# A change to a kernel

A Trainium2 kernel in raw Bass. Each change is traced through the code before it is run; then its result is given, and at the end why.

## The inputs

From the reference program:

~~~python
kernel_name = 'mk_lm_tower_d1_tok_ids4096_r4_e9ab71'
~~~

The reference program's inputs, by name, type and shape:

~~~text
x: int32 [16, 1024]
L0_tok_wte: float32 [1025, 64]
L0_tok_w1: float32 [1024, 64]
L0_tok_b1: float32 [64]
L0_tok_w2: float32 [64, 1024]
L0_tok_b2: float32 [1024]
L0_ffn_W: float32 [1024, 1024]
L0_ffn_bias: float32 [1024]
L0_ffn_A: float32 [16, 16, 1024]
L0_ffn_Bf: float32 [16, 1024, 16]
L0_ffn_coeffs: float32 [16]
L0_ffn_scales: float32 [16]
~~~

## The kernel

This version passes the check below. Parts that the changes do not touch are left out, as marked.

~~~python
import numpy as np
import concourse.bass as bass
from concourse import mybir
from concourse.alu_op_type import AluOpType as ALU
from contextlib import ExitStack
F32 = mybir.dt.float32
F32R = mybir.dt.float32r
I32 = mybir.dt.int32
U32 = mybir.dt.uint32
ACT = mybir.ActivationFunctionType
AX = mybir.AxisListType
P = 128
NSEQ, T, L = 16, 1024, 1024
E = 64
J = 16
VOCAB = 1024
NT = T // P
NE, R = 16, 16
ER = NE * R
KC = L // P
HALF = T // 2
EPS = 1e-5
GAP = 112.0
TOPK = 6
PAD = J
SPAN = PAD + T
XW = 32
NX = 8
def ge(eng, sem, count):
    if not isinstance(count, int) or count > 0:
        eng.wait_ge(sem, count)
def wait_alone(eng, sem, count, passed):
    eng.wait_ge(sem, count)
    if not isinstance(count, int):
        eng.sem_inc(passed, 1)
def tower_kernel(nc, ids, wte, w1, b1, w2, b2, wT, bias, aT, bfT, coeffs, scales,
                 ident, dft, idft, acf, lags, out, force_general=False):
    ctx = ExitStack()
    with ctx:
        def sb(name, shape, dt=F32):
            return ctx.enter_context(nc.sbuf_tensor(name, shape, dt))
        def ps(name, shape):
            return ctx.enter_context(nc.psum_tensor(name, shape, F32))
        def sem(name):
            return ctx.enter_context(nc.semaphore(name))
        xbar_twice = nc.dram_tensor("xbar_twice", (2 * L,), F32, kind="Internal").ap()
# ... lines 47 to 70 left out
        et_hh = [sb(f"et_hh{p}", [P, SPAN + 8], F32R) for p in range(2)]
        hT = [sb(f"hT{p}", [P, T]) for p in range(2)]
        u_hi = [sb(f"u_hi{p}", [P, T], F32R) for p in range(2)]
        u_lo = [sb(f"u_lo{p}", [P, T], F32R) for p in range(2)]
        xT = [sb(f"xT{p}", [P, NT // 2 * P], F32R) for p in range(2)]
        a_sb = [sb(f"a_sb{p}", [P, NT]) for p in range(2)]
# ... lines 77 to 114 left out
        b_hi, b_lo = w_hi[E:E + 1, :], w_lo[E:E + 1, :]
        bias_hi, bias_lo = u_hi[1][0:1, :], u_lo[1][0:1, :]
        g_hi, g_lo = u_hi[1][96:97, :], u_lo[1][96:97, :]
        def hankel(c):
            tile = (P * c + 512) > L
            return lagged[tile][:, P * c - 512 * tile:P * c - 512 * tile + 512]
# ... lines 121 to 126 left out
        def tiles_of(seq, odd_tiles):
            return seq.rearrange("p (j two n) -> p j two n", two=2, n=P)[:, :, odd_tiles, :]
        def pair_bank(bank, odd_tiles):
            return bank[E * odd_tiles:E * odd_tiles + E, :].rearrange("p (j n) -> p j n", n=P)
        def y_view(hh):
            return (mix_ps, sum_ps)[hh][:, 0:4 * (E + 3)].rearrange("p (j two n) -> p j two n", j=2, two=2)
        def in_pairs(rows):
            if len(rows.shape) == 2:
                return rows.rearrange("p (two j) -> p j two", two=2)
            return rows.rearrange("p (two j) n -> p j two n", two=2)
# ... lines 137 to 139 left out
        wT_in = [sem(f"wT_in{n}") for n in range(KC // 2)]
        zeros_set = sem("zeros_set")
        pads_hi = sem("pads_hi")
        pads_set = sem("pads_set")
        odd_sum_set = sem("odd_sum_set")
        shift_hi_set = sem("shift_hi_set")
        shift_set = sem("shift_set")
        pad_conv_done = sem("pad_conv_done")
        pad_conv_kept = sem("pad_conv_kept")
        w2_sum = sem("w2_sum")
        w2_mean = sem("w2_mean")
        w2_centred = sem("w2_centred")
        w2T_done = sem("w2T_done")
        w2T_kept = sem("w2T_kept")
        ones_set = sem("ones_set")
        blocks_zeroed = sem("blocks_zeroed")
        blocks_set = sem("blocks_set")
        hbar_set = sem("hbar_set")
        mom_done = sem("mom_done")
        mom_kept = sem("mom_kept")
        xbar_step = sem("xbar_step")
        xbar_stored = sem("xbar_stored")
        xa_done = sem("xa_done")
        xa_kept = sem("xa_kept")
        g_done = sem("g_done")
        base_hi_set = sem("base_hi_set")
        base_lo_set = sem("base_lo_set")
        g_hi_set = sem("g_hi_set")
        g_lo_set = sem("g_lo_set")
        row0_in, rows_in = sem("row0_in"), sem("rows_in")
        acf_done = sem("acf_done")
        acf_kept = sem("acf_kept")
        idx_ready = sem("idx_ready")
        rows_gathered = [sem(f"rows_gathered{p}") for p in range(2)]
        et_done = sem("et_done")
        et_hi_kept = sem("et_hi_kept")
        et_lo_kept = sem("et_lo_kept")
        et_top_kept = sem("et_top_kept")
        et_back_kept = sem("et_back_kept")
        conv_done = sem("conv_done")
        odd_kept = sem("odd_kept")
        shifts_added = sem("shifts_added")
        tanh_done = sem("tanh_done")
        h_done = sem("h_done")
        h_ready = sem("h_ready")
        h_saved = sem("h_saved")
        y_done = sem("y_done")
        prod_ready = sem("prod_ready")
        quad_ready = sem("quad_ready")
        var_ready = sem("var_ready")
        cert_step = sem("cert_step")
        scal_step = sem("scal_step")
        u_ready = sem("u_ready")
        x_step = sem("x_step")
        x_ready = sem("x_ready")
        h_hi_kept = sem("h_hi_kept")
        h_lo_kept = sem("h_lo_kept")
        ut_done = sem("ut_done")
        hi_kept = sem("hi_kept")
        lo_kept = sem("lo_kept")
        xt_done = sem("xt_done")
        xt_kept = sem("xt_kept")
        o_done = sem("o_done")
        oa_kept = sem("oa_kept")
        ov_kept = sem("ov_kept")
        stored = [sem(f"stored{q}") for q in range(4)]
        v_dve = sem("v_dve")
        v_pool = sem("v_pool")
        flag_set = sem("flag_set")
        g_pe, g_dve, g_act, g_pool = sem("g_pe"), sem("g_dve"), sem("g_act"), sem("g_pool")
        g_link = sem("g_link")
        pool_passed, sp_passed, dve_passed = (
            sem(f"{eng}_passed") for eng in ("pool", "sp", "dve"))
        g_table_in, g_stored = sem("g_table_in"), sem("g_stored")
        out_pairs = out.rearrange("s (q i p) o -> (s q) p i o", i=2, p=P)
        out_tiles = out.rearrange("s (i p) o -> (s i) p o", p=P)
        FIRST = 4
        def in_step(k, g, u):
            return isinstance(g, int) and 2 * g + u == k
        def steps(eng, step, after_step0, after_step1):
            for k in range(FIRST):
                step(k // 2, k % 2, True, k >= 1, k >= 2)
                if k == 0:
                    after_step0()
                if k == 1:
                    after_step1()
            with eng.Fori(FIRST // 2, NSEQ // 2) as g:
                step(g, 0, True, True, True)
                step(g, 1, True, True, True)
            for k in range(NSEQ, NSEQ + 2):
                step(k // 2, k % 2, False, k <= NSEQ, True)
        block = ctx.enter_context(nc.Block())
        @block.sync
        def _(sp):
            def load_wT(c):
                sp.dma_start(wT_sb[:, c:c + 2, :], wT[P * c:P * (c + 2), :].rearrange("(c p) n -> p c n", p=P)).then_inc(wT_in[c // 2], 16)
            def row_in(n, row):
                sp.dma_start(extra[n:n + 1, :].bitcast(F32), row.bitcast(F32)).then_inc(row0_in, 16)
            sp.dma_start(ids_sb[:, :], ids).then_inc(ids_in, 16)
            sp.dma_start(w2c[0:E, :], w2).then_inc(w2_in, 16)
            sp.dma_start(ident_sb[:, :], ident).then_inc(consts_in, 16)
            for half in range(2):
                sp.dma_start(w1_ld[E * half:E * half + E], w1.rearrange("(j e) n -> e j n", e=E)).then_inc(w1_in, 16)
            load_wT(0)
            sp.dma_start(aT_sb[:, :, :], aT.rearrange("(c p) n -> p c n", p=P)).then_inc(aT_in, 16)
            sp.wait_ge(rows_gathered[0], 16 * NT)
            for c in range(2, KC, 2):
                load_wT(c)
            sp.dma_start(bfT_sb[:, :, :], bfT.rearrange("(c p) n -> p c n", p=P)).then_inc(bfT_in, 16)
            sp.wait_ge(mom_kept, 5)
            for n in range(2):
                sp.dma_start(xbar_twice[L * n:L * (n + 1)].rearrange("(c p) -> c p", p=P), xbar_rows.bitcast(F32)).then_inc(xbar_stored, 16)
            sp.wait_ge(xbar_stored, 32)
            for n in range(2):
                width = L - P * n
# ... lines 255 to 265 left out
            for i in range(1, 4):
                sp.dma_start(extra[XW * i:XW * i + NX, :].bitcast(F32), extra[0:NX, :].bitcast(F32)).then_inc(rows_in, 16)
            def step(g, u, front, mid, back):
                if back:
                    c = 2 * (g - 1) + u
                    last = not front and not mid
                    for q in range(3 if last else 4):
                        sp.wait_ge(oa_kept, NT * c + 2 * q + 2)
# ... lines 274 to 295 left out
                        sp.wait_ge(used, count)
                        dst, rows = (table[:, 0, :], src) if n == 2 else (table, src.rearrange("(c p) n -> p c n", p=P))
                        sp.dma_start(dst, rows).then_inc(g_table_in, 16)
                        wait_alone(sp, g_table_in, 96 * t + 16 * n + 16, sp_passed)
                    sp.wait_ge(g_dve, 10 * t + 10)
                    sp.dma_start(out_tiles[bass.ds(t, 1)].rearrange("a p o -> (a p) o"), g_hT[:, :]).then_inc(g_stored, 16)
                    wait_alone(sp, g_stored, 16 * t + 16, sp_passed)
        @block.gpsimd
        def _(pool):
            def gather(s, p, uses):
                ge(pool, et_done, uses)
                pool.tensor_copy(idx_now[p][:, :], ids_sb[:, bass.ds(NT * s, NT)]).then_inc(idx_ready, 1)
                wait_alone(pool, idx_ready, s + 1, pool_passed)
            def gather_rows(p, i):
                pool.indirect_dma_start(
                    gathered[p][:, i, :], None, wte,
                    bass.IndirectOffsetOnAxis(ap=idx_now[p][:, i:i + 1].bitcast(U32), axis=0),
                ).then_inc(rows_gathered[p], 16)
            pool.memset(x_row[:, :, :, :].bitcast(F32), 0.0)
            pool.memset(minus_half[:, :], -0.5)
            pool.memset(g_ones[:, :], 1.0)
            pool.memset(cert_max[:, :], -3.0e38)
            pool.memset(h_row[:, :, E:E + 1], 2.0).then_inc(zeros_set, 1)
            pool.wait_ge(zeros_set, 1)
            pool.memset(x_row[:, :, :, 0:2].bitcast(F32), 1.0).then_inc(zeros_set, 1)
            pool.wait_ge(ids_in, 16)
            gather(0, 0, 0)
            for i in range(NT):
                gather_rows(0, i)
            def step(g, u, front, mid, back, last=False):
                a, b = 2 * g + u, 2 * g + u - 1
                more = front and not last
                if more:
                    gather(a + 1, 1 - u, a)
                    for i in range(NT if in_step(1, g, u) else 3):
                        gather_rows(1 - u, i)
                if mid:
                    pb = 1 - u
                    wait_alone(pool, var_ready, b + 1, pool_passed)
                    pool.tensor_scalar(var_eps[:, :], var[:, :], 1.0, EPS, ALU.mult, ALU.add).then_inc(scal_step, 1)
                    wait_alone(pool, scal_step, 7 * b + 1, pool_passed)
                    pool.tensor_tensor(inv_std[:, :], var_eps[:, :], minus_half[:, :], ALU.pow).then_inc(scal_step, 1)
                    wait_alone(pool, scal_step, 7 * b + 2, pool_passed)
                    pool.tensor_scalar(a_sb[pb][:, :], inv_std[:, :], 1.0, None, ALU.add).then_inc(scal_step, 1)
                    wait_alone(pool, scal_step, 7 * b + 3, pool_passed)
                    pool.tensor_tensor(a_sq[:, :], a_sb[pb][:, :], a_sb[pb][:, :], ALU.mult).then_inc(scal_step, 1)
                    wait_alone(pool, scal_step, 7 * b + 4, pool_passed)
                    pool.tensor_tensor(var2[:, :], a_sq[:, :], var[:, :], ALU.mult).then_inc(scal_step, 1)
                    wait_alone(pool, scal_step, 7 * b + 5, pool_passed)
                    pool.tensor_scalar(var2_eps[:, :], var2[:, :], 1.0, EPS, ALU.mult, ALU.add).then_inc(scal_step, 1)
                    wait_alone(pool, scal_step, 7 * b + 6, pool_passed)
                    pool.tensor_tensor(beta[:, :], var2_eps[:, :], minus_half[:, :], ALU.pow).then_inc(scal_step, 1)
                    if in_step(1, g, u):
                        pool.wait_ge(g_done, 1)
                    pool.wait_ge(h_ready, b + 1)
                    pool.tensor_copy(h_all[:, bass.ds(NT * E * b, NT * E)].rearrange("p (i e) -> p i e", i=NT),
                                     h_row[:, :, 0:E]).then_inc(h_saved, 1)
                if more and not in_step(1, g, u):
                    for i in range(3, NT):
                        gather_rows(1 - u, i)
            for k in range(FIRST):
                step(k // 2, k % 2, True, k >= 1, k >= 2)
            with pool.Fori(FIRST // 2, NSEQ // 2 - 1) as g:
                step(g, 0, True, True, True)
                step(g, 1, True, True, True)
            for k in range(NSEQ - 2, NSEQ + 2):
                step(k // 2, k % 2, k < NSEQ, k <= NSEQ, True, last=k == NSEQ - 1)
            pool.wait_ge(v_dve, 1)
            pool.partition_all_reduce(verdict[:, 4:5], verdict[:, 3:4], P, bass.bass_isa.ReduceOp.max).then_inc(v_pool, 1)
            pool.wait_ge(flag_set, 1)
            need = pool.value_load(flag[0:1, 0:1], min_val=0, max_val=1)
            with pool.If(need != 0):
                with pool.Fori(0, NSEQ * NT) as t:
                    for n in range(2):
                        pool.wait_ge(g_dve, 10 * t + (2, 7)[n])
                        pool.tensor_tensor(g_row[:, 4 * n + 1:4 * n + 2], g_row[:, 4 * n:4 * n + 1],
                                           minus_half[:, 0:1], ALU.pow).then_inc(g_pool, 1)
        @block.scalar
        def _(act):
            act.dma_start(w2c[E:E + 1, :], b2).then_inc(w2_in, 16)
            for half in range(2):
                act.dma_start(b1_col[E * half:E * half + E, :], b1).then_inc(b1_in, 16)
            act.dma_start(pad_col[:, :], wte[VOCAB:VOCAB + 1, :].rearrange("a e -> e a")).then_inc(pad_in, 16)
            act.dma_start(bias_row[:, :], bias).then_inc(bias_in, 16)
            act.dma_start(er_ld[:, 0:2], coeffs).then_inc(small_in, 16)
            act.dma_start(er_ld[:, 2:4], scales).then_inc(small_in, 16)
            act.wait_ge(b1_in, 32)
            nc.scalar.activation(hbar[0:E, :], b1_col[0:E, 0:1].to_broadcast([E, P]), ACT.Tanh).then_inc(hbar_set, 1)
            act.wait_ge(w2T_done, 1)
            for n, bank in enumerate((sum_ps, mix_ps)):
                nc.scalar.copy(w2cT[:, 4 * n:4 * n + 4, :],
                               bank[:, 0:4 * (E + 1)].rearrange("p (c n) -> p c n", c=4)).then_inc(w2T_kept, 1)
            act.wait_ge(w1_in, 32)
            nc.scalar.copy(shift_hi[:, :, :], w1_ld).then_inc(shift_hi_set, 1)
            nc.scalar.copy(w_hi[0:E + 1, :], w2c[:, :]).then_inc(base_hi_set, 1)
            act.wait_ge(bias_in, 16)
            nc.scalar.copy(bias_hi, bias_row[:, :]).then_inc(base_hi_set, 1)
            act.wait_ge(pad_conv_done, 1)
            nc.scalar.copy(odd[0:E, 0:1], conv_ps[0:E, 0:1]).then_inc(pad_conv_kept, 1)
            def tile_out(c, pc, i):
                q = i // 2
                if i % 2 == 0:
                    ge(act, stored[q], 16 * c)
                act.wait_ge(o_done, NT * c + i + 1)
                nc.scalar.activation(obuf[:, q, i % 2, 0:512], o_ps[:, 2 * (i % 2), :], ACT.Identity,
                                     bias=mean_sb[pc][:, i:i + 1], scale=a_sb[pc][:, i:i + 1]).then_inc(oa_kept, 1)
            def step(g, u, front, mid, back):
                a, b, c = 2 * g + u, 2 * g + u - 1, 2 * (g - 1) + u
                pb = 1 - u
                def keep_et_hi():
                    act.wait_ge(et_done, a + 1)
                    for odd_tiles in range(2):
                        nc.scalar.copy(tiles_of(et_hl[u][0:E, PAD:SPAN], odd_tiles),
                                       pair_bank(et_ps, odd_tiles)).then_inc(et_hi_kept, 1)
                def keep_et_back():
                    act.wait_ge(et_hi_kept, 2 * a + 2)
                    nc.scalar.copy(et_hh[u][E:P, PAD + 8:PAD + 8 + T], et_hl[u][0:E, PAD:SPAN].bitcast(F32)).then_inc(et_back_kept, 1)
                def keep_odd(hh):
                    act.wait_ge(conv_done, 2 * a + hh + 1)
                    ge(act, shifts_added, 2 * a + hh)
                    n = HALF - hh
                    nc.scalar.copy(odd[0:E, HALF * hh + 1:HALF * hh + 1 + n], conv_ps[E:P, 0:n]).then_inc(odd_kept, 1)
                def take_tanh(hh):
                    act.wait_ge(shifts_added, 2 * a + hh + 1)
                    rows = slice(E * hh, E * (hh + 1))
                    nc.scalar.activation(hT[u][rows, 0:HALF], hT[u][rows, 0:HALF], ACT.Tanh,
                                         bias=b1_col[rows, 0:1]).then_inc(tanh_done, 1)
                def keep_h_rows():
                    act.wait_ge(h_done, b + 1)
                    ge(act, h_saved, b)
                    nc.scalar.copy(in_pairs(h_row[:, :, 0:E]),
                                   sum_ps[:, :].rearrange("p (j two e) -> p j two e", two=2, e=E)).then_inc(h_ready, 1)
                if back:
                    tile_out(c, u, 0)
                if mid and not in_step(1, g, u):
                    keep_h_rows()
                if front:
# ... lines 433 to 439 left out
                if back:
                    tile_out(c, u, 2)
                    tile_out(c, u, 3)
                if mid:
                    act.wait_ge(tanh_done, 2 * b + 2)
                    nc.scalar.copy(u_hi[pb][0:E, 0:HALF], hT[pb][0:E, 0:HALF])
                    nc.scalar.copy(hT[pb][E:P, HALF:T].bitcast(F32R), hT[pb][E:P, 0:HALF])
                    nc.scalar.copy(u_hi[pb][0:E, HALF:T], hT[pb][E:P, 0:HALF]).then_inc(h_hi_kept, 1)
                if in_step(1, g, u):
                    act.wait_ge(row0_in, 16 * 5)
# ... lines 450 to 462 left out
                if front and not in_step(1, g, u):
                    keep_odd(1)
                if mid:
                    act.wait_ge(ut_done, b + 1)
                    for odd_tiles in range(2):
                        nc.scalar.copy(tiles_of(u_hi[pb][E:P, :], odd_tiles), pair_bank(sum_ps, odd_tiles)).then_inc(hi_kept, 1)
                    act.wait_ge(xt_done, b + 1)
                    nc.scalar.copy(xT[pb][:, :], et_ps[:, :]).then_inc(xt_kept, 1)
                if in_step(1, g, u):
                    keep_odd(1)
# ... lines 473 to 481 left out
            with act.If(need != 0):
                with act.Fori(0, NSEQ * NT) as t:
                    act.wait_ge(g_pe, 11 * t + 1)
                    nc.scalar.copy(g_hT[0:E + 1, 0:P], mix_ps[0:E + 1, 0:P]).then_inc(g_act, 1)
                    act.wait_ge(g_pe, 11 * t + 3)
                    nc.scalar.copy(hT[1][:, :], o_ps[:, 2:4, :].rearrange("p a n -> p (a n)")).then_inc(g_act, 1)
                    act.wait_ge(g_pe, 11 * t + 4)
                    spec = gathered[0][:, :, :].rearrange("p i n -> p (i n)")
# ... lines 490 to 495 left out
                    act.wait_ge(g_pe, 11 * t + 6)
                    nc.scalar.copy(hT[1][:, :], o_ps[:, 2:4, :].rearrange("p a n -> p (a n)")).then_inc(g_act, 1)
                    act.wait_ge(g_pe, 11 * t + 7)
                    nc.scalar.copy(gathered[1][:, :, :].rearrange("p i n -> p (i n)"),
                                   o_ps[:, 0:2, :].rearrange("p a n -> p (a n)")).then_inc(g_act, 1)
                    act.wait_ge(g_pe, 11 * t + 9)
                    nc.scalar.copy(hT[1][:, :], o_ps[:, 2:4, :].rearrange("p a n -> p (a n)")).then_inc(g_act, 1)
        @block.vector
        def _(dve):
# ... lines 505 to 510 left out
            dve.wait_ge(w2_mean, 1)
            nc.vector.tensor_scalar(w2c[:, :], w2c[:, :], w2mean[:, 0:1], None, ALU.subtract).then_inc(w2_centred, 1)
            dve.wait_ge(w1_in, 32)
            nc.vector.tensor_reduce(odd_sum[:, :], w1_ld[0:E].rearrange("p (j two) n -> p two n j", two=2)[:, 1], AX.X,
# ... lines 515 to 521 left out
            for p in range(2):
                nc.vector.tensor_tensor(et_hl[p][E:P, 0:PAD], pad_col[:, 0:1].to_broadcast([E, PAD]),
                                        et_hl[p][0:E, 0:PAD].bitcast(F32), ALU.subtract).then_inc(pads_set, 1)
            dve.wait_ge(mom_done, 1)
            nc.vector.tensor_copy(moments[:, E + 1:E + 2], w2mean[:, :])
# ... lines 527 to 531 left out
            for half in range(2):
                rows, js = slice(E * half, E * half + E), slice(J // 2 * half, J // 2 * (half + 1))
                nc.vector.tensor_tensor(shift_lo[rows, :, :], w1_ld[rows, js, :], shift_hi[rows, js, :].bitcast(F32),
                                        ALU.subtract).then_inc(shift_set, 1)
            dve.wait_ge(mom_done, 3)
            nc.vector.tensor_copy(last_moments[:, :], o_ps[:, 2, P + 1:P + 4])
# ... lines 538 to 551 left out
            def tile_out(c, pc, i):
                q = i // 2
                if i % 2 == 0:
                    ge(dve, stored[q], 16 * c)
                dve.wait_ge(o_done, NT * c + i + 1)
                nc.vector.tensor_scalar(obuf[:, q, i % 2, 512:L], o_ps[:, 2 * (i % 2) + 1, :], a_sb[pc][:, i:i + 1],
                                        mean_sb[pc][:, i:i + 1], ALU.mult, ALU.add).then_inc(ov_kept, 1)
            def keep_xbar_rows():
                dve.wait_ge(mom_done, 5)
                nc.vector.tensor_copy(xbar_rows, o_ps[0:KC, 2, 2 * P:3 * P]).then_inc(mom_kept, 1)
            def keep_xa():
                dve.wait_ge(small_in, 32)
                nc.vector.tensor_tensor(er_w[:, :], er_ld[:, 0:2], er_ld[:, 2:4], ALU.mult).then_inc(xa_kept, 1)
                dve.wait_ge(xa_done, 1)
                nc.vector.tensor_copy(xa_sb, sum_ps[0:E + 1, 0:ER]).then_inc(xa_kept, 1)
            def least_gap():
                dve.wait_ge(acf_done, 1)
                nc.vector.reduce_max(verdict[0:1, 1:2], o_ps[0:1, 2, :], AX.X).then_inc(acf_kept, 1)
                dve.wait_ge(acf_kept, 1)
                nc.vector.scalar_tensor_tensor(verdict[0:1, 2:3], o_ps[0:1, 3, 0:1], 1.0 - 1.0 / 512, verdict[0:1, 1:2],
                                               ALU.mult, ALU.subtract).then_inc(acf_kept, 1)
            def base_lo_halves():
                dve.wait_ge(base_hi_set, 2)
                nc.vector.tensor_tensor(w_lo[0:E + 1, :], w2c[:, :], w_hi[0:E + 1, :].bitcast(F32), ALU.subtract).then_inc(base_lo_set, 1)
                nc.vector.tensor_tensor(bias_lo, bias_row[:, :], bias_hi.bitcast(F32), ALU.subtract).then_inc(base_lo_set, 1)
            gw = o_ps[0:E, 0:2, :].rearrange("p a n -> p (a n)")
            gb = o_ps[E:E + 1, 0:2, :].rearrange("p a n -> p (a n)")
            def g_lo_halves():
                dve.wait_ge(row0_in, 16 * 5)
                dve.wait_ge(g_hi_set, 1)
                nc.vector.tensor_tensor(w_lo[E:P, :], gw, w_hi[E:P, :].bitcast(F32), ALU.subtract).then_inc(g_lo_set, 1)
                dve.wait_ge(g_hi_set, 2)
                nc.vector.tensor_tensor(g_lo, gb, g_hi.bitcast(F32), ALU.subtract).then_inc(g_lo_set, 1)
            def give_verdict():
                dve.wait_ge(v_pool, 1)
                nc.vector.scalar_tensor_tensor(verdict[0:1, 5:6], verdict[0:1, 0:1], 4.0 * L, verdict[0:1, 4:5], ALU.mult,
                                               ALU.add).then_inc(v_dve, 1)
                dve.wait_ge(v_dve, 2)
                nc.vector.tensor_scalar(verdict[0:1, 6:7], verdict[0:1, 2:3], 0.98, -2 * GAP * EPS, ALU.mult,
                                        ALU.add).then_inc(v_dve, 1)
                dve.wait_ge(v_dve, 3)
                nc.vector.tensor_tensor(verdict[0:1, 7:8], verdict[0:1, 5:6], verdict[0:1, 6:7], ALU.is_le).then_inc(v_dve, 1)
                dve.wait_ge(v_dve, 4)
                scale, shift = (0.0, 1.0) if force_general else (-1.0, 1.0)
                nc.vector.tensor_scalar(flag[:, :], verdict[0:1, 7:8], scale, shift, ALU.mult, ALU.add).then_inc(flag_set, 1)
            def step(g, u, front, mid, back):
                a, b, c = 2 * g + u, 2 * g + u - 1, 2 * (g - 1) + u
                pb = 1 - u
                if not front and not mid:
                    dve.wait_ge(cert_step, 3 * NSEQ)
                    nc.vector.reduce_max(verdict[:, 3:4], cert_max[:, :], AX.X).then_inc(v_dve, 1)
                def keep_et_lo():
                    for odd_tiles in range(2):
                        dve.wait_ge(et_hi_kept, 2 * a + odd_tiles + 1)
                        hi, lo = (tiles_of(et_hl[u][r:r + E, PAD:SPAN], odd_tiles) for r in (0, E))
                        nc.vector.tensor_tensor(lo, pair_bank(et_ps, odd_tiles), hi.bitcast(F32), ALU.subtract).then_inc(et_lo_kept, 1)
                def keep_et_top():
                    dve.wait_ge(et_hi_kept, 2 * a + 2)
                    nc.vector.tensor_copy(et_hh[u][0:E, PAD:SPAN], et_hl[u][0:E, PAD:SPAN].bitcast(F32)).then_inc(et_top_kept, 1)
                def add_shifts(hh):
                    dve.wait_ge(odd_kept, 2 * a + hh + 1)
                    cols = slice(HALF * hh, HALF * (hh + 1))
                    nc.vector.tensor_tensor(hT[u][E * hh:E * hh + E, 0:HALF], conv_ps[0:E, :], odd[0:E, cols],
                                            ALU.add).then_inc(shifts_added, 1)
                def variance(hh):
                    dve.wait_ge(h_ready, b + 1)
                    dve.wait_ge(y_done, 2 * b + hh + 1)
                    y, pairs = y_view(hh), slice(2 * hh, 2 * hh + 2)
                    products = prod[:, 4 * hh:4 * hh + 4, :].rearrange("p (j two) n -> p j two n", two=2)
                    nc.vector.tensor_tensor(products, y[:, :, :, 0:E + 1], in_pairs(h_row)[:, pairs], ALU.mult).then_inc(prod_ready, 1)
                    nc.vector.tensor_scalar(in_pairs(mean_sb[pb][:, :])[:, pairs], y[:, :, :, E + 1], last_moments[:, 1:2],
                                            None, ALU.add)
                    nc.vector.tensor_scalar(in_pairs(lin[:, :])[:, pairs], y[:, :, :, E + 2], last_moments[:, 2:3], None, ALU.add)
                    dve.wait_ge(prod_ready, 2 * b + hh + 1)
                    nc.vector.tensor_reduce(in_pairs(quad[:, :])[:, pairs], products, AX.X, ALU.add).then_inc(quad_ready, 1)
                def both(col):
                    return col[:, :].unsqueeze(2).to_broadcast([P, NT, 2])
                def scale_h():
                    dve.wait_ge(scal_step, 7 * b + 7)
                    nc.vector.tensor_tensor(bh_row, h_row[:, :, 0:E],
                                            beta[:, :].unsqueeze(2).to_broadcast([P, NT, E]), ALU.mult).then_inc(u_ready, 1)
                    nc.vector.reciprocal(inv_a[:, :], a_sb[pb][:, :]).then_inc(x_step, 1)
                    nc.vector.tensor_copy(x_row[:, :, :, 2:4], both(beta).unsqueeze(3).to_broadcast([P, NT, 2, 2])).then_inc(x_step, 1)
                    dve.wait_ge(x_step, 3 * b + 1)
                    nc.vector.tensor_copy(x_row[:, :, :, 5:7], both(inv_a).unsqueeze(3).to_broadcast([P, NT, 2, 2])).then_inc(x_step, 1)
                    dve.wait_ge(x_step, 3 * b + 2)
                    nc.vector.tensor_tensor(x_row[:, :, :, 4], both(beta), x_row[:, :, :, 2].bitcast(F32), ALU.subtract)
                    dve.wait_ge(x_step, 3 * b + 3)
                    nc.vector.tensor_tensor(x_row[:, :, :, 7], both(inv_a), x_row[:, :, :, 5].bitcast(F32),
                                            ALU.subtract).then_inc(x_ready, 1)
                if back:
                    tile_out(c, u, 0)
                if mid and not in_step(1, g, u):
                    variance(0)
                if front and (not back or in_step(1, g, u)):
                    keep_et_lo()
                if back:
                    tile_out(c, u, 1)
                if mid and in_step(1, g, u):
                    variance(0)
                if mid:
                    variance(1)
                    dve.wait_ge(quad_ready, 2 * b + 2)
                    nc.vector.tensor_scalar(var[:, :], quad[:, :], last_moments[:, 0:1], None, ALU.add).then_inc(var_ready, 1)
                if front and back:
                    keep_et_lo()
                if front:
                    keep_et_top()
                if in_step(0, g, u):
                    keep_xa()
                    keep_xbar_rows()
                    base_lo_halves()
                if back:
                    tile_out(c, u, 2)
                if back:
                    tile_out(c, u, 3)
                if mid:
                    dve.wait_ge(var_ready, b + 1)
                    nc.vector.tensor_scalar(cert[:, :], var[:, :], 2 * GAP + 4 * L, None, ALU.mult).then_inc(cert_step, 1)
                    dve.wait_ge(cert_step, 3 * b + 1)
                    nc.vector.scalar_tensor_tensor(cert[:, :], lin[:, :], -8.0 * L, cert[:, :], ALU.mult,
                                                   ALU.add).then_inc(cert_step, 1)
                    dve.wait_ge(cert_step, 3 * b + 2)
                    nc.vector.tensor_tensor(cert_max[:, :], cert_max[:, :], cert[:, :], ALU.max).then_inc(cert_step, 1)
                if mid:
                    dve.wait_ge(h_hi_kept, b + 1)
                    nc.vector.tensor_tensor(u_lo[pb][0:E, 0:HALF], hT[pb][0:E, 0:HALF], u_hi[pb][0:E, 0:HALF].bitcast(F32), ALU.subtract)
                    nc.vector.tensor_tensor(u_lo[pb][0:E, HALF:T], hT[pb][E:P, 0:HALF], hT[pb][E:P, HALF:T],
                                            ALU.subtract).then_inc(h_lo_kept, 1)
                if in_step(1, g, u):
                    g_lo_halves()
                    scale_h()
                if front:
                    add_shifts(0)
                if back:
                    tile_out(c, u, 4)
                if not front and not mid:
                    give_verdict()
                if back:
                    tile_out(c, u, 5)
                if mid and not in_step(1, g, u):
                    scale_h()
                if back and not front:
                    tile_out(c, u, 6)
                if front and not in_step(1, g, u):
                    add_shifts(1)
                if mid:
                    for odd_tiles in range(2):
                        dve.wait_ge(hi_kept, 2 * b + odd_tiles + 1)
                        nc.vector.tensor_tensor(tiles_of(u_lo[pb][E:P, :], odd_tiles), pair_bank(sum_ps, odd_tiles),
                                                tiles_of(u_hi[pb][E:P, :], odd_tiles).bitcast(F32), ALU.subtract).then_inc(lo_kept, 1)
                if in_step(1, g, u):
                    add_shifts(1)
                    least_gap()
                if back and front:
                    tile_out(c, u, 6)
                if back:
                    tile_out(c, u, 7)
            def after_step0():
                dve.wait_ge(xa_kept, 1)
                dve.wait_ge(xa_done, 2)
                for n in range(2):
                    nc.vector.tensor_scalar(xaT_sb[:, n, :], mix_ps[:, (E + 1) * n:(E + 1) * (n + 1)], er_w[:, n:n + 1],
                                            None, ALU.mult).then_inc(xa_kept, 1)
            steps(dve, step, after_step0, lambda: None)
            dve.wait_ge(flag_set, 1)
            need = dve.value_load(flag[0:1, 0:1], min_val=0, max_val=1)
            with dve.If(need != 0):
                ab0, ab1 = hT[0][:, :], hT[1][:, :]
                rows = u_rows[:, 0:L]
                spec_x, spec_w = (gathered[n][:, :, :].rearrange("p i n -> p (i n)") for n in range(2))
                left, right = (o_ps[:, n:n + 2, :].rearrange("p a n -> p (a n)") for n in (0, 2))
                lag_row = obuf[:, 0, 0, :]
                LINKS = 26
                with dve.Fori(0, NSEQ * NT) as t:
                    count = [0]
                    def link(ins):
                        count[0] += 1
                        ins.then_inc(g_link, 1)
                        wait_alone(dve, g_link, LINKS * t + count[0], dve_passed)
                    def variance_eps(src, col):
                        for n in range(2):
                            last = nc.vector.bn_stats(g_stats[:, 6 * n:6 * n + 6], src[:, 512 * n:512 * (n + 1)])
                        link(last)
                        link(nc.vector.bn_aggr(g_mv[:, :], g_stats[:, :]))
                        nc.vector.tensor_scalar(g_row[:, col:col + 1], g_mv[:, 1:2], EPS, None, ALU.add).then_inc(g_dve, 1)
# ... lines 738 to 743 left out
                    dve.wait_ge(g_pool, 2 * t + 1)
                    nc.vector.tensor_scalar(ab0, left, g_mv[:, 0:1], g_row[:, 1:2], ALU.subtract, ALU.mult).then_inc(g_dve, 1)
                    dve.wait_ge(g_pe, 11 * t + 5)
                    link(nc.vector.tensor_copy(ab0, right))
# ... lines 748 to 771 left out
                    nc.vector.tensor_tensor(ab0[:, 0:h_], ab0[:, 0:h_], left[:, 0:h_], ALU.add)
                    link(nc.vector.tensor_tensor(ab0[:, h_:L], ab0[:, h_:L], left[:, h_:L], ALU.subtract))
                    nc.vector.tensor_tensor(ab0[0:1, 0:P], xc[0:1, 0:P], wc[0:1, 0:P], ALU.mult)
                    nc.vector.tensor_tensor(ab0[0:1, h_:h_ + P], xs[0:1, 0:P], ws[0:1, 0:P], ALU.mult).then_inc(g_dve, 1)
# ... lines 776 to 778 left out
                    dve.wait_ge(g_pool, 2 * t + 2)
                    nc.vector.tensor_scalar(ab0, rows, g_mv[:, 0:1], g_row[:, 5:6], ALU.subtract, ALU.mult).then_inc(g_dve, 1)
                    dve.wait_ge(g_pe, 11 * t + 10)
                    for n in range(2):
# ... lines 783 to 790 left out
        def _(pe):
# ... lines 792 to 798 left out
            def weight_product(c, halves):
                if c % 2 == 0:
                    pe.wait_ge(wT_in[c // 2], 16)
                for n in halves:
                    mm(o_ps[0:E + 1, n, :], w2cT[:, c, :], wT_sb[:, c, 512 * n:512 * (n + 1)], start=(c == 0), stop=False)
            def xa_product(first, end):
                pe.wait_ge(aT_in, 16)
                for c in range(first, end):
                    last = mm(sum_ps[0:E + 1, 0:ER], w2cT[:, c, :], aT_sb[:, c, :], start=(c == 0), stop=(c == KC - 1))
                return last
            pe.wait_ge(w2T_kept, 2)
            for c in range(KC):
                last = mm(o_ps[0:E + 1, 2, 0:E + 1], w2cT[:, c, :], w2cT[:, c, :], start=(c == 0), stop=(c == KC - 1))
            last.then_inc(mom_done, 1)
            weight_product(0, (0,))
            pe.wait_ge(mom_kept, 1)
            pe.wait_ge(hbar_set, 1)
            pe.wait_ge(ones_set, 1)
            mm(o_ps[0:E + 1, 3, P:P + 1], moments[:, 0:E + 1], hbar[:, 0:1], start=True, stop=True).then_inc(mom_done, 1)
            weight_product(0, (1,))
            pe.wait_ge(mom_kept, 2)
            mm(o_ps[:, 2, P:P + 1], hbar[:, :], moments[:, E + 2:E + 3], start=True, stop=True)
            mm(o_ps[:, 2, P + 1:P + 4], hbar[E:E + 1, :], moments[E:E + 1, E:E + 3], start=True, stop=True).then_inc(mom_done, 1)
            tr(o_ps[:, 3, 0:E + 1], hbar[:, :], ident_sb[0:E + 1, 0:E + 1]).then_inc(mom_done, 1)
            pe.wait_ge(odd_sum_set, 1)
            pe.wait_ge(pad_in, 16)
            mm(conv_ps[0:E, 0:1], odd_sum[:, :], pad_col[:, :], start=True, stop=True).then_inc(pad_conv_done, 1)
            xa_product(0, KC // 2)
            def xbar_by_rows():
                pe.wait_ge(mom_kept, 4)
                tr(o_ps[0:KC, 2, 2 * P:3 * P], xbar_col[:, :], ident_sb[:, :]).then_inc(mom_done, 1)
            def xa_by_columns():
                pe.wait_ge(xa_kept, 2)
                for n in range(2):
                    last = tr(mix_ps[:, (E + 1) * n:(E + 1) * (n + 1)], xa_sb[:, P * n:P * (n + 1)], ident_sb[0:E + 1, 0:E + 1])
                last.then_inc(xa_done, 1)
            def low_rank_products():
                pe.wait_ge(bfT_in, 16)
                for e in range(2):
                    for n in range(2):
                        last = mm(o_ps[0:E + 1, n, :], xaT_sb[:, e, :], bfT_sb[:, e, 512 * n:512 * (n + 1)], start=False, stop=(e == 1))
                last.then_inc(g_done, 1)
            def xbar_correlation():
                pe.wait_ge(hankel_in, 32)
                pe.wait_ge(xbar_step, 2)
                for c in range(KC):
                    mm(o_ps[0:1, 2, :], xbar_col_r[:, c:c + 1], hankel(c), start=(c == 0), stop=(c == KC - 1))
                for c in range(KC):
                    last = mm(o_ps[0:1, 3, 0:1], xbar_col[:, c:c + 1], xbar_col[:, c:c + 1], start=(c == 0), stop=(c == KC - 1))
                last.then_inc(acf_done, 1)
            def step(g, u, front, mid, back):
                a, b, c = 2 * g + u, 2 * g + u - 1, 2 * (g - 1) + u
                pb = 1 - u
                def main_products(i):
                    cols = slice(P * i, P * (i + 1))
                    factors = ((u_hi[u][:, cols], w_hi), (u_lo[u][:, cols], w_hi), (u_hi[u][:, cols], w_lo))
                    for n in range(2):
                        for f, (lhsT, rhs) in enumerate(factors):
                            last = mm(o_ps[:, 2 * (i % 2) + n, :], lhsT, rhs[:, 512 * n:512 * (n + 1)],
                                      start=(i % 2 == 0 and f == 0), stop=(i % 2 == 1 and f == len(factors) - 1))
                    return last
                def even_tile(q):
                    if q == 0:
                        pe.wait_ge(h_hi_kept, c + 1)
                        pe.wait_ge(h_lo_kept, c + 1)
                        pe.wait_ge(hi_kept, 2 * c + 2)
                        pe.wait_ge(lo_kept, 2 * c + 2)
                        pe.wait_ge(xt_kept, c + 1)
                    ge(pe, oa_kept, NT * c + 2 * q - 1)
                    ge(pe, ov_kept, NT * c + 2 * q - 1)
                    main_products(2 * q)
                def four_rank_terms(q):
                    if q == 0 and in_step(2, g, u):
                        pe.wait_ge(rows_in, 48)
                        pe.wait_ge(acf_kept, 2)
                    ge(pe, oa_kept, NT * c + 2 * q)
                    ge(pe, ov_kept, NT * c + 2 * q)
                    for k in range(4):
                        rows = slice(XW * k, XW * k + NX)
                        ins = mm(o_ps[:, k, :], xT[u][rows, P * q:P * (q + 1)], extra[rows, 512 * (k % 2):512 * (k % 2 + 1)],
                                 start=(k >= 2), stop=(k < 2))
                        if k == 1:
                            ins.then_inc(o_done, 1)
                def odd_tile(q):
                    main_products(2 * q + 1).then_inc(o_done, 1)
                def transpose_scaled():
                    pe.wait_ge(u_ready, b + 1)
                    for j in range(NT // 2):
                        last = tr(sum_ps[:, P * j:P * (j + 1)], bh_row[:, 2 * j:2 * j + 2, :].rearrange("p i e -> p (i e)"),
                                  ident_sb[:, :])
                    last.then_inc(ut_done, 1)
                    pe.wait_ge(x_ready, b + 1)
                    ge(pe, et_lo_kept, 2 * (a + front))
                    for q in range(NT // 2):
                        last = tr(et_ps[:, P * q:P * (q + 1)],
                                  x_row[:, 2 * q:2 * q + 2, :, :].bitcast(F32).rearrange("p i d x -> p (i d x)"), ident_sb[:, :])
                    last.then_inc(xt_done, 1)
                def transpose_rows():
                    pe.wait_ge(rows_gathered[u], 16 * NT * (g + 1))
                    ge(pe, et_lo_kept, 2 * a)
                    ge(pe, xt_kept, a - 1)
                    for j in range(NT // 2):
                        last = tr(et_ps[:, P * j:P * (j + 1)],
                                  gathered[u][:, 2 * j:2 * j + 2, :].rearrange("p i e -> p (i e)"), ident_sb[:, :])
                    last.then_inc(et_done, 1)
                def transpose_h():
                    ge(pe, hi_kept, 2 * b)
                    ge(pe, lo_kept, 2 * b)
                    pe.wait_ge(tanh_done, 2 * b + 2)
                    for j in range(NT // 2):
                        last = tr(sum_ps[:, P * j:P * (j + 1)], hT[pb][:, P * j:P * (j + 1)], ident_sb[:, :])
                    last.then_inc(h_done, 1)
                def moments_of(hh):
                    if hh == 0 and in_step(1, g, u):
                        pe.wait_ge(xa_kept, 4)
                    if hh == 1:
                        pe.wait_ge(h_ready, b + 1)
                    bank, width = (mix_ps, sum_ps)[hh], 2 * (E + 3)
                    for n in range(2):
                        col = P * (2 * hh + n)
                        last = mm(bank[:, width * n:width * (n + 1)], hT[pb][:, col:col + P], moments_two[:, :], start=True, stop=True)
                    last.then_inc(y_done, 1)
                def conv_half(hh):
# ... lines 922 to 927 left out
                    ge(pe, shifts_added, 2 * a + hh)
                    col = PAD + HALF * hh
                    for m in range(J // 2):
                        mm(conv_ps[:, :], shift_hi[:, 2 * m:2 * m + 2, :], et_hl[u][:, col - 2 * m:col - 2 * m + HALF],
                           start=(m == 0), stop=False)
                    if hh == 0:
                        pe.wait_ge(et_top_kept, a + 1)
                        pe.wait_ge(et_back_kept, a + 1)
                    for m in range(J // 4):
                        last = mm(conv_ps[:, :], shift_lo[:, 2 * m:2 * m + 2, :], et_hh[u][:, col - 2 * m:col - 2 * m + HALF],
                                  start=False, stop=(m == J // 4 - 1))
                    last.then_inc(conv_done, 1)
# ... lines 940 to 964 left out
                if back:
                    even_tile(0)
                    four_rank_terms(0)
                if mid:
                    transpose_h()
                    moments_of(0)
                if front:
                    transpose_rows()
                if back:
                    odd_tile(0)
                if mid:
                    moments_of(1)
                if back:
# ... lines 978 to 989 left out
                if front:
                    conv_half(1)
                if mid:
                    transpose_scaled()
                if back and front:
# ... lines 995 to 998 left out
            def after_step1():
                pe.wait_ge(g_hi_set, 2)
                pe.wait_ge(g_lo_set, 2)
# ... lines 1002 to 1005 left out
            with pe.If(need != 0):
                ab0, ab1 = hT[0][:, :], hT[1][:, :]
                spec_w = gathered[1][:, :, :].rearrange("p i n -> p (i n)")
                left, right = (o_ps[:, n:n + 2, :].rearrange("p a n -> p (a n)") for n in (0, 2))
                table = obuf[:, :, :, :].rearrange("p a b n -> p (a b) n")
                def transpose_all():
                    for c in range(KC):
                        last = tr(right[:, P * c:P * (c + 1)], ab0[:, P * c:P * (c + 1)], ident_sb[:, :])
                    last.then_inc(g_pe, 1)
                def spectrum():
                    for m in range(KC):
                        for c in range(KC):
                            last = mm(left[:, P * m:P * (m + 1)], table[:, c, P * m:P * (m + 1)], ab1[:, P * c:P * (c + 1)],
                                      start=(c == 0), stop=(c == KC - 1))
                    last.then_inc(g_pe, 1)
                def rows_from(dst, lhsT):
                    for n in range(2):
                        for c in range(KC):
                            last = mm(dst[:, 512 * n:512 * (n + 1)], lhsT[:, P * c:P * (c + 1)], table[:, c, 512 * n:512 * (n + 1)],
                                      start=(c == 0), stop=(c == KC - 1))
                    last.then_inc(g_pe, 1)
# ... lines 1027 to 1067 left out
def kernel(**inputs):
# ... lines 1069 to 1081 left out
    arrays = {
# ... lines 1083 to 1093 left out
        "lags": np.tile(np.arange(L, dtype=np.float32), (P, 1)),
# ... lines 1095 to 1097 left out
    args = {n: nc.dram_tensor(f"in_{n}", v.shape, mybir.dt.from_np(v.dtype), kind="ExternalInput").ap()
            for n, v in arrays.items()}
    out = nc.dram_tensor("out", (NSEQ, T, L), F32, kind="ExternalOutput").ap()
# ... lines 1101 to 1104 left out
~~~

## The check

Each version is built for the chip and then run in the instruction-level simulator with its race detector on. The run must end, and the outputs must be finite and agree with the reference within bounds. A version can fail by a data race, a semaphore race, a deadlock, NaN or inf, wrong values, a read of memory that it has not written, or a refusal by the build. The simulator fills memory that was never written with NaN and refuses most reads of bytes that still belong to an earlier tile. The race detector takes semaphore waits and drains, with what follows from them, as order. Queue order serves between TensorE's matmuls and transposes, except in the row-tile case below; on another engine it does not order a compute instruction's write after an earlier compute instruction's read, whatever the distance. It also counts as data races, when nothing orders them, two engines on one PSUM bank and 32-partition quadrant, reads included; two matmuls from different row tiles of one tiling mode into one bank and quadrant; and two Pool instructions in which different Q7 cores both read or both write the same 16 partitions, the cores being counted from each operand's start partition. A wait on an engine's compute instruction covers its earlier compute instructions. Most reads of SBUF or PSUM bytes last written under another tensor's name are refused, padding included.

## Change 1, to the kernel above

~~~diff
--- before.py
+++ after.py
@@ -350,6 +350,11 @@
                     pool.wait_ge(h_ready, b + 1)
                     pool.tensor_copy(h_all[:, bass.ds(NT * E * b, NT * E)].rearrange("p (i e) -> p i e", i=NT),
                                      h_row[:, :, 0:E]).then_inc(h_saved, 1)
+                    wait_alone(pool, h_saved, b + 1, pool_passed)
+                    wait_alone(pool, h_hi_kept, b + 1, pool_passed)
+                    pool.tensor_tensor(u_lo[pb][0:E, 0:HALF], hT[pb][0:E, 0:HALF], u_hi[pb][0:E, 0:HALF].bitcast(F32), ALU.subtract)
+                    pool.tensor_tensor(u_lo[pb][0:E, HALF:T], hT[pb][E:P, 0:HALF], hT[pb][E:P, HALF:T],
+                                       ALU.subtract).then_inc(h_lo_kept, 1)
                 if more and not in_step(1, g, u):
                     for i in range(3, NT):
                         gather_rows(1 - u, i)
@@ -673,11 +678,6 @@
                                                    ALU.add).then_inc(cert_step, 1)
                     dve.wait_ge(cert_step, 3 * b + 2)
                     nc.vector.tensor_tensor(cert_max[:, :], cert_max[:, :], cert[:, :], ALU.max).then_inc(cert_step, 1)
-                if mid:
-                    dve.wait_ge(h_hi_kept, b + 1)
-                    nc.vector.tensor_tensor(u_lo[pb][0:E, 0:HALF], hT[pb][0:E, 0:HALF], u_hi[pb][0:E, 0:HALF].bitcast(F32), ALU.subtract)
-                    nc.vector.tensor_tensor(u_lo[pb][0:E, HALF:T], hT[pb][E:P, 0:HALF], hT[pb][E:P, HALF:T],
-                                            ALU.subtract).then_inc(h_lo_kept, 1)
                 if in_step(1, g, u):
                     g_lo_halves()
                     scale_h()
~~~

### Trace

1. Hunk 1 (Pool, `step`, inside `if mid`): after the copy into `h_all`, adds waits on `h_saved` b+1 and `h_hi_kept` b+1. Two `pool.tensor_tensor` subtractions then write `u_lo[pb][0:E, 0:HALF]` and `[0:E, HALF:T]` from `hT[pb]` and `u_hi[pb]`; the second increments `h_lo_kept`.
 Hunk 2 (DVE, `step`): removes the same two subtractions, their wait on `h_hi_kept` and their increment.

2. Operands. All are SBUF, so the PSUM ban on GpSimd does not apply. Each access spans 64 partitions by 512 columns. The first subtraction has every operand at partition 0. The second has both inputs at partition 64 and its output at 0. Dtypes are as on DVE. The arithmetic is unchanged.

3. Do the counts hold? `h_lo_kept` still rises once per b, so `pe.wait_ge(h_lo_kept, c + 1)` sees 1 after b=0, 2 after b=1 and 16 after b=15. Pool's `mid` runs for k=1 to 16, matching DVE's. The new semaphore waits name b+1 and each has one producer stream. The counts agree.

4. Can Pool stall in a cycle? In step 2 (b=1), `h_hi_kept` 2 needs ACT past `tile_out(c, u, 2)` and `3`, hence PE and DVE on sequence 0. Those need the rows of sequence 2, which Pool gathered in step 1. The gathers now delayed (`for i in range(3, NT)`) feed sequence 3, used in step 3. ACT's `ge(act, h_saved, b)` needs an earlier copy only. In step 1 the `g_done` wait was there already. No printed line closes a cycle.

5. Does the removal of DVE's reads expose `hT[pb]`? Its next DVE write is `add_shifts` of sequence b+2, one step later. There PE's `even_tile(0)` waits `h_lo_kept` c+1 with c=b, then comes `conv_done`, ACT's `odd_kept`, and DVE's `dve.wait_ge(odd_kept, ...)`. Pool's read precedes this. Part of `conv_half` is left out, but its printed increment comes later in PE's queue.
 For `u_lo[pb]`, from b=2 on, the older readers are PE's products of sequence b-2. ACT waited for all of their `o_done` in the previous step before its `h_hi_kept` increment, so that overwrite is ordered.

6. Pool neighbours before the addition: the `h_all` copy reads 128 partitions from 0, so core 4 reads 64-79. The second subtraction starts its inputs at 64, so counted from the operand core 0 reads 64-79. Here `wait_alone(pool, h_saved, b + 1, pool_passed)` orders the pair. Between the two subtractions, cores 0-3 write 0-63 in both; the inputs lie on 0-63 and then on 64-127, so no two cores share a group.

7. Pool neighbours after the addition: what comes next on compute? For b=0 (step 1) no gathers follow, since `not in_step(1, g, u)` is false. Step 2 opens with `gather(3, 1, 2)`: `ge(pool, et_done, 2)`, then `pool.tensor_copy(idx_now[p][:, :], ids_sb[:, ...])`. The index tile serves gathers into 128-partition tiles, so the copy starts at 0 and core 4 reads partitions 64-79. The subtraction has core 0 reading 64-79, and likewise cores 1-3 against 5-7.

8. Does `et_done` 2 follow from the subtraction? It comes from PE's `transpose_rows` in step 1, which waits on `rows_gathered[1]`, `et_lo_kept` 2 and earlier queue work. The PE wait on `h_lo_kept` 1 is in `even_tile(0)` of step 2, because c = a-2. So `et_done` 2 can arrive before Pool's subtraction of b=0 even starts.
 A middle trip, a=6, b=5: the subtraction raises `h_lo_kept` to 6. Step 7's gather waits `et_done` 7, raised in PE's step 6, which has waited only `h_lo_kept` 5. The gap is the same. The intervening `gather_rows` calls carry no wait.

9. Is Pool queue order enough? The Trainium skill's GPSIMD page says consecutive Pool instructions are not a barrier between Q7 cores: each core begins the next instruction when its share is done. The check counts different cores reading the same 16 partitions as a race. The next Pool wait that could cover the subtraction is `idx_ready`, and it stands after the copy.

10. Last trips: at k=15 and later no gather runs, and the `v_dve` wait comes well later; the exposure lies in steps 1 to 13 or so, and is the same on every trip. Part of PE's `step` is left out, so a hidden wait on `h_lo_kept` before `transpose_rows` cannot be excluded, but no printed line shows one.

11. Ranking: values, counts and cross-engine order appear sound. The unordered pair is the second subtraction and the next step's index copy, first met in step 2. A data race is the forecast.

Verdict before the run: it fails with a data race (chance of passing: 24 in 100).

### Result

The version failed with a data race.

~~~text
RaceCondition: Serialization hazard (Pool instruction with Q7 core 4 reading SBUF partitions 64-79 then Pool instruction with Q7 core 0 reading SBUF partitions 64-79): the earlier instruction completes at semaphore $148 >= 256 and engine Pool has only waited for $148 >= 128 when the current instruction issues; two Q7 cores both reading, or both writing, the same 16 SBUF partitions at the same time can corrupt data and hang the Pool engine (seen on trn2 hardware). Make the Pool engine wait for the earlier instruction's completion before it issues the current one.
Earlier instruction:
I-423 :  PL DMACopy out=[dt.float32@gathered0_set+448:[[1024, 128], [1, 64]]] in=[dt.float32@in_wte_set:[[64, 1025], [1, 64]], dt.uint32@idx_now0_set+7:[[8, 128], [1, 1]], R[Pool_last_index_421]] queue=qPoolDynamic mode=Copy oob_is_err=True cce_op=AluOpType.bypass single_packet=False ant_dge_precooked=False  update:S[rows_gathered0]+=16
Current instruction:
I-444 :  PL TensorTensor out=[dt.float32r@u_lo0_set+512:[[1024, 64], [1, 512]]] in=[dt.float32@hT0_set+65536:[[1024, 64], [1, 512]], dt.float32@hT0_set+66048:[[1024, 64], [1, 512]]] op=AluOpType.subtract  update:S[h_lo_kept]++1
~~~

## Trying a fix

The message pairs a gather with the second new subtraction of step 1 (b=0, pb=0). `I-423` is `gather_rows(0, 7)` for sequence 2; it completes at 256, the 8 + 8 gathers on `rows_gathered[0]` at 16 each. It reads `idx_now0` from partition 0, so core 4 reads 64-79. `I-444` reads `hT0` from partition 64, so core 0 does. Pool has waited only for 128, sequence 0's rows; step 7 of the trace saw only the later index copy. The repair tried here puts this step's gathers before that subtraction: 8 in step 1, 3 in steps 2 to 14. The previous step's remaining five are covered through `y_done` and `var_ready`. The mirror slip follows it: `gather_rows` from 3, the next `tensor_copy` into `idx_now`, and the final `partition_all_reduce` need a wait on `h_lo_kept`.

~~~diff
--- before.py
+++ after.py
@@ -353,7 +353,11 @@
                     wait_alone(pool, h_saved, b + 1, pool_passed)
                     wait_alone(pool, h_hi_kept, b + 1, pool_passed)
+                    if more:
+                        issued = NT if in_step(1, g, u) else 3
+                        wait_alone(pool, rows_gathered[pb], 16 * NT * (g + u) + 16 * issued, pool_passed)
                     pool.tensor_tensor(u_lo[pb][0:E, 0:HALF], hT[pb][0:E, 0:HALF], u_hi[pb][0:E, 0:HALF].bitcast(F32), ALU.subtract)
                     pool.tensor_tensor(u_lo[pb][0:E, HALF:T], hT[pb][E:P, 0:HALF], hT[pb][E:P, HALF:T],
                                        ALU.subtract).then_inc(h_lo_kept, 1)
+                    wait_alone(pool, h_lo_kept, b + 1, pool_passed)
                 if more and not in_step(1, g, u):
                     for i in range(3, NT):
~~~

The wait names 256 in step 1 and 128 * (g + u) + 48 later, exactly what Pool has issued by then, so it ends and covers every gather in flight. Increments not counted come from gathers issued after it. The `h_lo_kept` wait separates the subtraction from all later Pool work, and neither wait depends on another engine's progress. The remaining risks are left-out lines, a cycle through the delayed gathers, and rounding of the float32r output on Pool. Chance of passing: 80 in 100.

The patched version passed the check.

The pass confirms that the two waits suffice; it was not run on a chip. The fault is cured with both subtractions still on Pool. Given up is overlap: Pool stands until its gathers land, and the later `gather_rows` wait for the subtraction. The `rows_gathered` wait also holds back the first subtraction, which starts at partition 0 and needs no such order. No run tested either wait alone, so the need for the one on `h_lo_kept` is not proven.

## Why change 1 failed

The deciding rule is that two Pool instructions in which different Q7 cores read the same 16 partitions need order between them: a wait that covers the earlier one's completion, or an explicit drain. It comes from the message and the check; that a gather's index read counts so rests on the message alone.

In the original kernel the gathers were the same, but DVE did the subtraction, so no Pool compute operand started at partition 64 beside them. The chip would be exposed too: the hazard is real on trn2, with corruption or a hang possible (not run).

The trace in hindsight. The forecast was right, by the right rule but the wrong pair. Step 7 decided it with "core 0 reading 64-79".

Step 6 took as the earlier neighbour only "the `h_all` copy". The eight `gather_rows` of step 1 were also outstanding, and the `h_saved` wait does not cover them.

Step 11 is false in "The unordered pair is the second subtraction and the next step's index copy": the reported pair lies within step 1.

Step 10 is too narrow in "steps 1 to 13 or so": in step 14 `gather_rows` from 3 on still follows a subtraction, as in steps 2 to 13, with no wait between. Nor does the `v_dve` wait coming "well later" help the last subtraction (b=15): no printed wait that leads to `v_dve` 1 names `h_lo_kept` 16, so `partition_all_reduce` is likely unordered with it too. No run reached these pairs.

The pair of steps 7 and 8, subtraction then index copy, was not reached; it is likely also unordered. In the patched version the wait on `h_lo_kept` orders it. Step 7 inferred the index tile's shape, whose declaration is not printed, from the gathers it serves (the message's `idx_now0` access of 128 partitions bears it out), and step 10 rested on left-out lines of PE's `step`.

To carry over. When a compute instruction with an operand that starts at a partition other than 0, such as 64, moves to Pool, compare its core-to-partition map, reads against reads and writes against writes, with every Pool instruction still outstanding before it, indirect DMAs and their own completion semaphores included, as well as with those after it.
